# A change to a kernel

A Trainium2 kernel in raw Bass. Each change is traced through the code before it is run; then its result is given, and at the end why.

## The inputs

From the reference program:

~~~python
kernel_name = 'mk_xattn_ffn_d1_seqx_r8_abd9f0'
~~~

The reference program's inputs, by name, type and shape:

~~~text
x: float32 [16, 64, 256]
ctx_2048: float32 [16, 64, 256]
L0_xattn_Wi: float32 [768, 16]
L0_xattn_bi: float32 [16]
L0_xattn_Wf: float32 [768, 16]
L0_xattn_bf: float32 [16]
L0_xattn_ln_scale: float32 [256]
L0_ffn_w1: float32 [1024, 256]
L0_ffn_w2: float32 [1024, 256]
L0_ffn_w3: float32 [256, 1024]
~~~

## The kernel

This version passes the check below.

~~~python
from contextlib import ExitStack
import numpy as np
import concourse.bass as bass
from concourse import mybir
from concourse.alu_op_type import AluOpType as ALU
F32 = mybir.dt.float32
BF16 = mybir.dt.bfloat16
F16 = mybir.dt.float16
ACT = mybir.ActivationFunctionType
X = mybir.AxisListType.X
P = 128
B, S, E = 16, 64, 256
H, DH = 16, 16
FF = 4 * E
TOK = B * S
TILES = TOK // P
BPT = P // S
JE = E // P
JF = FF // P
PAIRS = H // 2
HALF = TILES // 2
CHUNKS = 2 * PAIRS
DV = DH + 1
PR = 2 * DV
GC = 2 * H
PIECES = 3
NG = HALF * H
KG = 4
GR = KG * DH
QH = 32
QUARTERS = TOK * H // (S * BPT * QH)
NEG = -1e30
LN_EPS, HEAD_EPS, RMS_EPS, Q_EPS = 1e-5, 1e-6, 1e-6, 1e-5
QMAX = 127.0
ROUND16 = 1536.0
ROUND32 = 12582912.0
LAG = 3
def constants():
    same = (np.arange(P)[:, None] // S) == (np.arange(P)[None, :] // S)
    tri = (same & (np.arange(P)[:, None] <= np.arange(P)[None, :])).astype(np.float32)
    own_rows = np.stack([(np.arange(P) // DH % KG == h) for h in range(KG)], 1).astype(np.float32)
    cf = np.concatenate([np.eye(P, dtype=np.float32), tri, -tri, own_rows], 1)
    cb = np.zeros((P, 2 * P + S + QH), np.float32)
    for h in range(2):
        cb[np.arange(S), h * S + np.arange(S)] = 1.0
    cb[:, P:2 * P] = np.eye(P)
    cb[:S, 2 * P:2 * P + S] = np.where(np.arange(S)[None, :] < np.arange(S)[:, None], NEG, 0.0)
    for p in range(PIECES):
        cb[p * QH:(p + 1) * QH, 2 * P + S:] = np.eye(QH)
    return cf, cb.astype(mybir.dt.np(BF16)), np.eye(P, dtype=np.float16)
def build(nc, x, ctxT, vpair, wgate, bgate, lnw, w1T, w2T, w3T, cf, cb, ch, out):
    x_v = x.rearrange("(t p) e -> p t e", p=P)
    out_v = out.rearrange("(t p) e -> p t e", p=P)
    ctx = ExitStack()
    with ctx:
        def sb(name, shape, dt=F32):
            return ctx.enter_context(nc.sbuf_tensor(name, shape, dt))
        def sem(name):
            return ctx.enter_context(nc.semaphore(name))
        bank = [ctx.enter_context(nc.psum_tensor(f"bank{i}", [P, 512], F32)) for i in range(8)]
        bank16 = [b[:, :].bitcast(F16) for b in bank]
        xs = sb("xs", [P, TILES, E])
        kT = sb("kT", [P, JE, TOK])
        vs = sb("vs", [P, B * PAIRS, DH])
        wg = sb("wg", [P, 3 * JE, GC])
        gbias = sb("gbias", [P, GC])
        lnb = sb("lnb", [P, E])
        w1f = sb("w1f", [P, JE * FF])
        w2f = sb("w2f", [P, JE * FF])
        w3f = sb("w3f", [P, JF * E])
        cfs = sb("cfs", [P, 3 * P + KG])
        cbs = sb("cbs", [P, 2 * P + S + QH], BF16)
        id16 = sb("id16", [P, P], F16)
        ident, tri, ntri = (cfs[:, i * P:(i + 1) * P] for i in range(3))
        own_rows = cfs[:, 3 * P:3 * P + KG]
        mask_lhsT, identb = cbs[:, 0:P], cbs[:, P:2 * P]
        mask_row = cbs[:, 2 * P:2 * P + S]
        head_of_row = cbs[:, 2 * P + S:]
        st = sb("st", [P, TILES, 6])
        mv = sb("mv", [P, TILES, 2])
        sd = sb("sd", [P, TILES])
        rstd = sb("rstd", [P, TILES])
        q = sb("q", [P, TILES, E])
        qT = sb("qT", [P, JE, TOK])
        wkv = sb("wkv", [P, JE, GC])
        ga = sb("ga", [P, 2, TILES, H])
        nabs = sb("nabs", [P, TILES, H])
        eab = sb("eab", [P, TILES, H])
        l1p = sb("l1p", [P, TILES, H])
        lf = sb("lf", [P, TILES, H])
        gm = sb("gm", [P, P])
        mx = sb("mx", [P, P])
        nfm = sb("nfm", [P, P])
        res = sb("res", [P, P])
        parts = sb("parts", [P, PIECES, P], BF16)
        mrows = sb("mrows", [P, QUARTERS, P], BF16)
        sel = sb("sel", [P, 2, PAIRS, P], BF16)
        gT = sb("gT", [P, PAIRS, TILES, BPT])
        warm = sb("warm", [P, 512], BF16)
        floor = sb("floor", [P, TILES * H])
        kbd = sb("kbd", [P, JE, KG, TOK])
        vsum = sb("vsum", [P, B * PAIRS])
        vbd = sb("vbd", [P, B * PAIRS, PR])
        D = sb("D", [P, 3, 512])
        C = sb("C", [P, 2, 512])
        hs = sb("hs", [P, NG, DV])
        sq = sb("sq", [P, NG, DH])
        sm = sb("sm", [P, 10, NG])
        hn = sb("hn", [P, NG, DH])
        hl = sb("hl", [P, HALF, E])
        x1 = sb("x1", [P, TILES, E])
        ts = sb("ts", [P, 12, TILES])
        xq = sb("xq", [P, TILES, E], F16)
        xqT = sb("xqT", [P, TILES, JE * P], BF16)
        wabs = sb("wabs", [P, 6])
        wsum = sb("wsum", [P, 3])
        wall = sb("wall", [P, 3])
        wmean = sb("wmean", [P, 3])
        wscale = sb("wscale", [P, 3])
        w1q = sb("w1q", [P, JE, FF], BF16)
        w2q = sb("w2q", [P, JE, FF], BF16)
        w3q = sb("w3q", [P, JF, E], BF16)
        wtmp = vs[:, :, :].rearrange("p n d -> p (n d)")
        minus_one = sb("minus_one", [P, 1])
        nhalf = sb("nhalf", [P, HALF])
        sil = D
        hb = kbd[:, 0, :, :]
        hsq = sq[:, :, :].rearrange("p n d -> p (n d)")
        fs = sb("fs", [P, 8, TILES])
        hq = sb("hq", [P, 2, FF], F16)
        hqT = sb("hqT", [P, 2, FF], BF16)
        otmp = C[:, :, E:]
        ob = C[:, :, 0:E]
        names = """ld_x0 ld_x1 ld_c ld_wg ld_k0 ld_k1 ld_gb ld_v ld_ln ld_w1 ld_w2 ld_w3 st_out0 st_out1
            dve_chain pool_chain act_chain warm_ready var_ready sd_ready q_ready qT_ready kbd0_ready kbd1_ready
            wkv_ready gates_ready nabs_ready l1p_ready lf_ready gF_ready parts_ready nfm_ready
            nfmT_ready floor_ready vzero_ready vbd_ready sel_ready gT_laid gT_ready mrows_laid mrows_ready
            L_ready Lg_ready D_ready qk_ready C_ready cv_done h_evac sq_ready w_ready sw_ready hn_ready
            x1_ready z_ready centred ra_ready qx_ready xq_ready xT_ready xqT_ready c_ready
            wabs_ready wmean_ready wq_laid wq_ready
            up_done sil_ready h_ready am_ready ss_ready rn_ready qs_ready hq_ready hT_ready
            hqT_even hqT_odd down_done os_ready o_scaled out_ready""".split()
        s = {n: sem(n) for n in names}
        block = ctx.enter_context(nc.Block())
        def pairs_of(c):
            bh = c // PAIRS
            for tl in range(HALF):
                for b2 in range(BPT):
                    yield tl, b2, bh * HALF + tl
        @block.sync
        def _(sp):
            for half in range(2):
                ht = slice(half * HALF, (half + 1) * HALF)
                sp.dma_start(xs[:, ht, :], x_v[:, ht, :]).then_inc(s[f"ld_x{half}"], 16)
                tok = slice(half * HALF * P, (half + 1) * HALF * P)
                sp.dma_start(kT[:, :, tok], ctxT.rearrange("(j p) n -> p j n", p=P)[:, :, tok]
                             ).then_inc(s[f"ld_k{half}"], 16)
            sp.dma_start(vs[:, :, :], vpair.rearrange("p (n d) -> p n d", d=DH)).then_inc(s["ld_v"], 16)
            sp.dma_start(lnb[:, :], lnw.partition_broadcast(P)).then_inc(s["ld_ln"], 16)
            sp.dma_start(id16[:, :], ch).then_inc(s["ld_ln"], 16)
            for wf, wT, name in ((w1f, w1T, "ld_w1"), (w2f, w2T, "ld_w2"), (w3f, w3T, "ld_w3")):
                j = wT.shape[0] // P
                sp.dma_start(wf[:, :].rearrange("p (j n) -> p j n", j=j),
                             wT.rearrange("(j p) n -> p j n", p=P)).then_inc(s[name], 16)
            for t in range(TILES):
                sp.wait_ge(s["out_ready"], t + 1)
                sp.dma_start(out_v[:, t, :], ob[:, t % 2, :]).then_inc(s[f"st_out{t % 2}"], 16)
            for i in range(2):
                sp.wait_ge(s[f"st_out{i}"], 16 * TILES // 2)
        @block.gpsimd
        def _(pool):
            chain = [0]
            def link(ins):
                chain[0] += 1
                ins.then_inc(s["pool_chain"], 1)
                pool.wait_ge(s["pool_chain"], chain[0])
            g = nc.gpsimd
            link(g.memset(vbd[:, :, :], 0.0))
            link(g.memset(nhalf[:, :], -0.5))
            link(g.memset(minus_one[:, :], -1.0))
            for h in range(2):
                g.memset(vbd[h * S:(h + 1) * S, :, h * DV + DH], 1.0).then_inc(s["vzero_ready"], 1)
                pool.wait_ge(s["vzero_ready"], h + 1)
            pool.wait_ge(s["ld_wg"], 16)
            g.tensor_tensor(wkv[:, :, :], wg[:, JE:2 * JE, :], wg[:, 2 * JE:, :], ALU.add).then_inc(s["wkv_ready"], 1)
            g.memset(mrows[:, :, :], 0.0).then_inc(s["sel_ready"], 1)
            pool.wait_ge(s["ld_c"], 32)
            g.tensor_scalar(sel[:, :, :, :].rearrange("p a b (h t) -> p (a b h) t", h=2),
                            head_of_row.unsqueeze(2).to_broadcast([P, QH, S]), 1.0, 0.0, ALU.mult, ALU.add
                            ).then_inc(s["sel_ready"], 1)
            pool.wait_ge(s["ld_k0"], 16)
            pool.wait_ge(s["ld_k1"], 16)
            for h in range(KG):
                g.tensor_scalar(kbd[:, 1, h, :], kT[:, 1, :], own_rows[:, h:h + 1], 0.0, ALU.mult, ALU.add
                                ).then_inc(s["kbd1_ready"], 1)
            pool.wait_ge(s["vbd_ready"], 2)
            for n, (wf, wq) in enumerate(((w1f, w1q), (w2f, w2q), (w3f, w3q))):
                pool.wait_ge(s["wabs_ready"], 2 * n + 2)
                link(g.tensor_tensor(wsum[:, n:n + 1], wabs[:, 2 * n:2 * n + 1], wabs[:, 2 * n + 1:2 * n + 2], ALU.add))
                link(g.partition_all_reduce(wall[:, n:n + 1], wsum[:, n:n + 1], P, bass.bass_isa.ReduceOp.add))
                g.tensor_scalar(wmean[:, n:n + 1], wall[:, n:n + 1], 1.0 / (E * FF), Q_EPS, ALU.mult, ALU.max
                                ).then_inc(s["wmean_ready"], 1)
                pool.wait_ge(s["wmean_ready"], n + 1)
                link(g.tensor_tensor(wscale[:, n:n + 1], wmean[:, n:n + 1], minus_one[:, :], ALU.pow))
                link(g.tensor_scalar(wtmp, wf[:, :], wscale[:, n:n + 1], ROUND32, ALU.mult, ALU.add))
                g.tensor_scalar(wq[:, :, :].rearrange("p a b -> p (a b)"), wtmp, 1.0, -ROUND32,
                                ALU.mult, ALU.add).then_inc(s["wq_laid"], 1)
                pool.wait_ge(s["wq_laid"], n + 1)
            pool.wait_ge(s["ld_ln"], 32)
            def x1_of(bh):
                pool.wait_ge(s["hn_ready"], bh + 1)
                hv = hn[:, :, :].rearrange("p (t h) d -> p t (h d)", t=HALF)
                link(g.tensor_tensor(hl[:, :, :], hv, lnb[:, :].unsqueeze(1).to_broadcast([P, HALF, E]), ALU.mult))
                ht = slice(bh * HALF, (bh + 1) * HALF)
                g.tensor_tensor(x1[:, ht, :], hl[:, :, :], xs[:, ht, :], ALU.add).then_inc(s["x1_ready"], 1)
            def centre_x(bh):
                ht = slice(bh * HALF, (bh + 1) * HALF)
                pool.wait_ge(s["z_ready"], bh + 1)
                for t in range(bh * HALF, (bh + 1) * HALF):
                    last = g.tensor_scalar(q[:, t, :], x1[:, t, :], 1.0, ts[:, 11, t:t + 1], ALU.mult, ALU.add)
                last.then_inc(s["centred"], 1)
                g.tensor_tensor(ts[:, 2, ht], ts[:, 1, ht], nhalf[:, :], ALU.pow).then_inc(s["ra_ready"], 1)
            def quantise_x(bh):
                pool.wait_ge(s["qx_ready"], bh + 1)
                for t in range(bh * HALF, (bh + 1) * HALF):
                    last = g.tensor_scalar(xq[:, t, :], q[:, t, :], ts[:, 6, t:t + 1], ROUND16, ALU.mult, ALU.add)
                last.then_inc(s["xT_ready"], 1)
            x1_of(0)
            centre_x(0)
            quantise_x(0)
            x1_of(1)
            def inverse_rms(t):
                pool.wait_ge(s["ss_ready"], t + 1)
                pool.wait_ge(s["c_ready"], t // HALF + 1)
                link(g.tensor_scalar(fs[:, 1, t:t + 1], fs[:, 0, t:t + 1], ts[:, 9, t:t + 1], RMS_EPS,
                                     ALU.mult, ALU.add))
                link(g.tensor_tensor(fs[:, 2, t:t + 1], fs[:, 1, t:t + 1], nhalf[:, 0:1], ALU.pow))
                g.tensor_tensor(fs[:, 3, t:t + 1], fs[:, 2, t:t + 1], ts[:, 8, t:t + 1], ALU.mult
                                ).then_inc(s["rn_ready"], 1)
            def quantise_h(t):
                pool.wait_ge(s["qs_ready"], t + 1)
                if t >= 2:
                    pool.wait_ge(s["hT_ready"], t - 1)
                g.tensor_scalar(hq[:, t % 2, :], hb[:, t % 4, :], fs[:, 6, t:t + 1], ROUND16, ALU.mult, ALU.add
                                ).then_inc(s["hq_ready"], 1)
            def add_residual(t):
                pool.wait_ge(s["o_scaled"], t + 1)
                if t >= 2:
                    pool.wait_ge(s[f"st_out{t % 2}"], 16 * (t // 2))
                g.tensor_tensor(ob[:, t % 2, :], otmp[:, t % 2, :], x1[:, t, :], ALU.add).then_inc(s["out_ready"], 1)
            for i in range(TILES + LAG):
                if i < TILES:
                    inverse_rms(i)
                if 1 <= i <= TILES:
                    quantise_h(i - 1)
                if i == 1:
                    centre_x(1)
                if i == 2:
                    quantise_x(1)
                if i >= LAG:
                    add_residual(i - LAG)
        @block.scalar
        def _(act):
            a = nc.scalar
            act.dma_start(wg[:, :, :], wgate.rearrange("p (j g) -> p j g", g=GC)).then_inc(s["ld_wg"], 16)
            act.dma_start(cfs[:, :], cf).then_inc(s["ld_c"], 16)
            act.dma_start(cbs[:, :], cb).then_inc(s["ld_c"], 16)
            act.dma_start(gbias[:, :], bgate.partition_broadcast(P)).then_inc(s["ld_gb"], 16)
            def make_kbd(j, h):
                a.activation(kbd[:, j, h, :], kT[:, j, :], ACT.Copy, scale=own_rows[:, h:h + 1]
                             ).then_inc(s["kbd0_ready"], 1)
            def evacuate_qT(k):
                act.wait_ge(s["qT_ready"], k + 1)
                a.activation(qT[:, :, 2 * k * P:2 * (k + 1) * P].rearrange("p j (u c) -> p j u c", u=2),
                             bank[k][:, :].rearrange("p (u j c) -> p j u c", u=2, j=JE), ACT.Copy
                             ).then_inc(s["q_ready"], 1)
            for half in range(2):
                act.wait_ge(s["var_ready"], half + 1)
                a.activation(sd[:, half * HALF:(half + 1) * HALF], sd[:, half * HALF:(half + 1) * HALF], ACT.Sqrt
                             ).then_inc(s["sd_ready"], 1)
            act.wait_ge(s["sd_ready"], 2)
            a.activation(eab[:, 0, 0:1], sd[:, 0:1], ACT.Exp, scale=0.0).then_inc(s["act_chain"], 1)
            for k in range(TILES // 2):
                evacuate_qT(k)
            act.wait_ge(s["ld_k0"], 16)
            act.wait_ge(s["ld_k1"], 16)
            act.wait_ge(s["ld_c"], 32)
            make_kbd(0, 0)
            make_kbd(0, 1)
            make_kbd(0, 2)
            make_kbd(0, 3)
            act.wait_ge(s["act_chain"], 1)
            act.wait_ge(s["nabs_ready"], 1)
            a.activation(eab[:, :, :], nabs[:, :, :], ACT.Exp).then_inc(s["act_chain"], 1)
            act.wait_ge(s["act_chain"], 2)
            a.activation(l1p[:, :, :], eab[:, :, :], ACT.Ln, bias=1.0).then_inc(s["l1p_ready"], 1)
            def weight_sum(i):
                n, half = i // 2, i % 2
                wf = (w1f, w2f, w3f)[n]
                if half == 0:
                    act.wait_ge(s[("ld_w1", "ld_w2", "ld_w3")[n]], 16)
                if i:
                    act.wait_ge(s["wabs_ready"], i)
                w = wf.shape[1] // 2
                a.activation(sq[:, :, :].rearrange("p n d -> p (n d)"), wf[:, half * w:(half + 1) * w], ACT.Abs,
                             accum_out=wabs[:, i:i + 1]).then_inc(s["wabs_ready"], 1)
            def evacuate_heads(bh):
                act.wait_ge(s["cv_done"], PAIRS * (bh + 1))
                if bh:
                    act.wait_ge(s["hn_ready"], bh)
                for tl in range(HALF):
                    a.activation(hs[:, tl * H:(tl + 1) * H, :].rearrange("p n d -> p (n d)"),
                                 bank[4 + tl][:, 0:H * DV], ACT.Copy).then_inc(s["h_evac"], 1)
            def square_heads(bh):
                act.wait_ge(s["h_evac"], HALF * (bh + 1))
                if bh == 0:
                    act.wait_ge(s["wabs_ready"], 6)
                a.activation(sq[:, :, :], hs[:, :, 0:DH], ACT.Square).then_inc(s["sq_ready"], 1)
            def sqrt_heads(bh):
                act.wait_ge(s["w_ready"], bh + 1)
                a.activation(sm[:, 7, :], sm[:, 6, :], ACT.Sqrt).then_inc(s["sw_ready"], 1)
            def decay(c):
                act.wait_ge(s["Lg_ready"], c + 1)
                a.activation(D[:, c % 3, :], D[:, c % 3, :], ACT.Exp).then_inc(s["D_ready"], 1)
            for c in range(CHUNKS):
                if c == PAIRS + 2:
                    evacuate_heads(0)
                decay(c)
                if c == 0:
                    act.wait_ge(s["nfmT_ready"], 1)
                    a.activation(floor[:, :], bank[6][:, 0:P], ACT.Exp).then_inc(s["floor_ready"], 1)
                if 1 <= c <= 6:
                    weight_sum(c - 1)
                if c == PAIRS + 2:
                    square_heads(0)
                if c == PAIRS + 3:
                    sqrt_heads(0)
            evacuate_heads(1)
            square_heads(1)
            sqrt_heads(1)
            for i in range(TILES + LAG):
                t = i - LAG
                if t >= 0 and t % 2 == 0:
                    act.wait_ge(s["hT_ready"], t + 1)
                    if t >= 2:
                        act.wait_ge(s["down_done"], t - 1)
                    a.activation(hqT[:, t % 2, :], bank16[(4, 6)[t % 2]], ACT.Copy, bias=-ROUND16
                                 ).then_inc(s["hqT_even"], 1)
                if i < TILES:
                    act.wait_ge(s["c_ready"], i // HALF + 1)
                    for f in range(2):
                        act.wait_ge(s["up_done"], 2 * i + f + 1)
                        a.activation(sil[:, f, :], bank[2 * f][:, :], ACT.Silu, scale=ts[:, 7, i:i + 1]
                                     ).then_inc(s["sil_ready"], 1)
                    act.wait_ge(s["h_ready"], 2 * i + 2)
                    if i:
                        act.wait_ge(s["ss_ready"], i)
                    a.activation(hsq, hb[:, i % 4, :], ACT.Square, accum_out=fs[:, 0, i:i + 1]
                                 ).then_inc(s["ss_ready"], 1)
                if t >= 0:
                    act.wait_ge(s["down_done"], t + 1)
                    act.wait_ge(s["os_ready"], t + 1)
                    if t >= 2:
                        act.wait_ge(s["out_ready"], t - 1)
                    a.activation(otmp[:, t % 2, :], bank[7][:, 0:E], ACT.Copy, scale=ts[:, 10, t:t + 1]
                                 ).then_inc(s["o_scaled"], 1)
        @block.vector
        def _(dve):
            chain = [0]
            def link(ins):
                chain[0] += 1
                ins.then_inc(s["dve_chain"], 1)
                dve.wait_ge(s["dve_chain"], chain[0])
            v = nc.vector
            v.memset(warm[:, :], 0.0).then_inc(s["warm_ready"], 1)
            for half in range(2):
                dve.wait_ge(s[f"ld_x{half}"], 16)
                tiles = range(half * HALF, (half + 1) * HALF)
                for t in tiles:
                    last = v.bn_stats(st[:, t, :], xs[:, t, :])
                link(last)
                for t in tiles:
                    last = v.bn_aggr(mv[:, t, :], st[:, t, :])
                link(last)
                v.tensor_scalar(sd[:, half * HALF:(half + 1) * HALF], mv[:, half * HALF:(half + 1) * HALF, 1],
                                LN_EPS, None, ALU.add).then_inc(s["var_ready"], 1)
            for half in range(2):
                dve.wait_ge(s["sd_ready"], half + 1)
                link(v.reciprocal(rstd[:, half * HALF:(half + 1) * HALF], sd[:, half * HALF:(half + 1) * HALF]))
                for t in range(half * HALF, (half + 1) * HALF):
                    v.tensor_scalar(q[:, t, :], xs[:, t, :], mv[:, t, 0:1], rstd[:, t:t + 1],
                                    ALU.subtract, ALU.mult).then_inc(s["xq_ready"], 1)
            dve.wait_ge(s["ld_v"], 16)
            dve.wait_ge(s["vzero_ready"], 2)
            link(v.tensor_reduce(vsum[:, :], vs[:, :, :], X, ALU.add))
            link(v.tensor_scalar(vsum[:, :], vsum[:, :], 1.0 / DH, None, ALU.mult))
            for h in range(2):
                r = slice(h * S, (h + 1) * S)
                v.tensor_tensor(vbd[r, :, h * DV:h * DV + DH], vs[r, :, :],
                                vsum[r, :].unsqueeze(2).to_broadcast([S, B * PAIRS, DH]), ALU.subtract
                                ).then_inc(s["vbd_ready"], 1)
            dve.wait_ge(s["gates_ready"], 1)
            dve.wait_ge(s["ld_gb"], 16)
            for n in range(2):
                last = v.tensor_tensor(ga[:, n, :, :],
                                       bank[4][:, 0:TILES * GC].rearrange("p (t g) -> p t g", g=GC)[:, :, n * H:(n + 1) * H],
                                       gbias[:, n * H:(n + 1) * H].unsqueeze(1).to_broadcast([P, TILES, H]), ALU.add)
            link(last)
            fg = ga[:, 1, :, :]
            v.scalar_tensor_tensor(out=nabs[:, :, :], in0=fg, scalar=-1.0, in1=fg, op0=ALU.mult, op1=ALU.min
                                   ).then_inc(s["nabs_ready"], 1)
            dve.wait_ge(s["l1p_ready"], 1)
            v.scalar_tensor_tensor(out=lf[:, :, :], in0=fg, scalar=0.0, in1=l1p[:, :, :], op0=ALU.min,
                                   op1=ALU.subtract).then_inc(s["lf_ready"], 1)
            dve.wait_ge(s["gF_ready"], 1)
            link(v.tensor_copy(gm[:, :], bank[5][:, 0:P]))
            for b in range(BPT):
                c = slice(b * S, (b + 1) * S)
                last = v.tensor_tensor_scan(mx[:, c], gm[:, c], gm[:, c], -3e38, ALU.max, ALU.max)
            link(last)
            link(v.tensor_scalar(parts[:, 0, :], mx[:, :], -1.0, None, ALU.mult))
            v.scalar_tensor_tensor(out=nfm[:, :], in0=bank[5][:, P:2 * P], scalar=-1.0, in1=mx[:, :],
                                   op0=ALU.mult, op1=ALU.subtract).then_inc(s["nfm_ready"], 1)
            link(v.scalar_tensor_tensor(out=res[:, :], in0=mx[:, :], scalar=-1.0, in1=parts[:, 0, :],
                                        op0=ALU.mult, op1=ALU.subtract))
            link(v.tensor_copy(parts[:, 1, :], res[:, :]))
            v.tensor_tensor(parts[:, 2, :], res[:, :], parts[:, 1, :], ALU.subtract).then_inc(s["parts_ready"], 1)
            dve.wait_ge(s["gT_laid"], 1)
            v.tensor_copy(gT[:, :, :, :].rearrange("p h t b -> p b t h"),
                          bank[7][:, 0:P].rearrange("p (b t h) -> p b t h", b=BPT, t=TILES)
                          ).then_inc(s["gT_ready"], 1)
            dve.wait_ge(s["mrows_laid"], 1)
            dve.wait_ge(s["sel_ready"], 1)
            v.tensor_copy(mrows[0:PIECES * QH, :, :].rearrange("p q c -> p (q c)"), bank[4][0:PIECES * QH, :]
                          ).then_inc(s["mrows_ready"], 1)
            def normaliser(bh):
                dve.wait_ge(s["h_evac"], HALF * (bh + 1))
                dve.wait_ge(s["floor_ready"], 1)
                link(v.scalar_tensor_tensor(out=sm[:, 0, :], in0=hs[:, :, DH], scalar=-1.0, in1=hs[:, :, DH],
                                            op0=ALU.mult, op1=ALU.max))
                link(v.scalar_tensor_tensor(out=sm[:, 1, :], in0=sm[:, 0, :], scalar=DH ** -0.5,
                                            in1=floor[:, bh * NG:(bh + 1) * NG], op0=ALU.mult, op1=ALU.max))
                link(v.tensor_scalar(sm[:, 2, :], sm[:, 1, :], HEAD_EPS, DH ** 0.5, ALU.add, ALU.mult))
                link(v.reciprocal(sm[:, 3, :], sm[:, 2, :]))
                link(v.tensor_tensor(sm[:, 4, :], sm[:, 3, :], sm[:, 3, :], ALU.mult))
            def head_variance(bh):
                dve.wait_ge(s["sq_ready"], bh + 1)
                link(v.tensor_reduce(sm[:, 5, :], sq[:, :, :], X, ALU.add))
                link(v.tensor_tensor(sm[:, 5, :], sm[:, 5, :], sm[:, 4, :], ALU.mult))
                v.tensor_scalar(sm[:, 6, :], sm[:, 5, :], 1.0 / DH, HEAD_EPS, ALU.mult, ALU.add
                                ).then_inc(s["w_ready"], 1)
            def head_norm(bh):
                dve.wait_ge(s["sw_ready"], bh + 1)
                link(v.reciprocal(sm[:, 8, :], sm[:, 7, :]))
                link(v.tensor_tensor(sm[:, 9, :], sm[:, 8, :], sm[:, 3, :], ALU.mult))
                if bh:
                    dve.wait_ge(s["x1_ready"], bh)
                v.tensor_tensor(hn[:, :, :], hs[:, :, 0:DH], sm[:, 9, :].unsqueeze(2).to_broadcast([P, NG, DH]),
                                ALU.mult).then_inc(s["hn_ready"], 1)
            def statistics(bh):
                ht = slice(bh * HALF, (bh + 1) * HALF)
                dve.wait_ge(s["x1_ready"], bh + 1)
                for t in range(bh * HALF, (bh + 1) * HALF):
                    last = v.bn_stats(st[:, t, :], x1[:, t, :])
                link(last)
                for t in range(bh * HALF, (bh + 1) * HALF):
                    last = v.bn_aggr(mv[:, t, :], st[:, t, :])
                link(last)
                v.tensor_scalar(ts[:, 11, ht], mv[:, ht, 0], -1.0, None, ALU.mult)
                v.tensor_scalar(ts[:, 1, ht], mv[:, ht, 1], 1.0 + RMS_EPS, RMS_EPS * LN_EPS, ALU.mult, ALU.add
                                ).then_inc(s["z_ready"], 1)
            def factors_x(bh):
                ht = slice(bh * HALF, (bh + 1) * HALF)
                dve.wait_ge(s["centred"], bh + 1)
                link(v.tensor_reduce(ts[:, 0, ht], q[:, ht, :], X, ALU.max, apply_absolute_value=True))
                dve.wait_ge(s["ra_ready"], bh + 1)
                link(v.tensor_tensor(ts[:, 3, ht], ts[:, 0, ht], ts[:, 2, ht], ALU.mult))
                link(v.tensor_scalar(ts[:, 4, ht], ts[:, 3, ht], Q_EPS, None, ALU.max))
                link(v.reciprocal(ts[:, 5, ht], ts[:, 4, ht]))
                v.scalar_tensor_tensor(out=ts[:, 6, ht], in0=ts[:, 5, ht], scalar=QMAX, in1=ts[:, 2, ht],
                                       op0=ALU.mult, op1=ALU.mult).then_inc(s["qx_ready"], 1)
                dve.wait_ge(s["wmean_ready"], 2)
                v.tensor_scalar(ts[:, 7, ht], ts[:, 4, ht], wmean[:, 0:1], 1.0 / QMAX, ALU.mult, ALU.mult)
                link(v.tensor_scalar(ts[:, 8, ht], ts[:, 4, ht], wmean[:, 1:2], 1.0 / QMAX, ALU.mult, ALU.mult))
                v.scalar_tensor_tensor(out=ts[:, 9, ht], in0=ts[:, 8, ht], scalar=1.0 / FF, in1=ts[:, 8, ht],
                                       op0=ALU.mult, op1=ALU.mult).then_inc(s["c_ready"], 1)
            def clip_weights(n):
                wq = (w1q, w2q, w3q)[n][:, :, :].rearrange("p a b -> p (a b)")
                dve.wait_ge(s["wq_laid"], n + 1)
                v.tensor_scalar(wq, wq, 1.0, -1.0, ALU.min, ALU.max).then_inc(s["wq_ready"], 1)
            def evacuate_xT(bh):
                dve.wait_ge(s["xqT_ready"], 2 * bh + 1)
                bk = bank16[0] if bh == 0 else bank16[5]
                v.tensor_scalar(xqT[:, bh * HALF:(bh + 1) * HALF, :].rearrange("p t c -> p (t c)"), bk,
                                ROUND16, None, ALU.subtract).then_inc(s["xqT_ready"], 1)
            def add_g(c):
                hp, bh = c % PAIRS, c // PAIRS
                dve.wait_ge(s["L_ready"], c + 1)
                if c >= 3:
                    dve.wait_ge(s["C_ready"], c - 2)
                g_col = gT[:, hp, bh * HALF:(bh + 1) * HALF, :].rearrange("p t b -> p (t b)")
                v.tensor_tensor(D[:, c % 3, :].rearrange("p (n c) -> p n c", c=S),
                                bank[c % 2][:, :].rearrange("p (n c) -> p n c", c=S),
                                g_col.unsqueeze(2).to_broadcast([P, HALF * BPT, S]), ALU.add
                                ).then_inc(s["Lg_ready"], 1)
            dve.wait_ge(s["gT_ready"], 1)
            add_g(0)
            add_g(1)
            for c in range(CHUNKS):
                dve.wait_ge(s["D_ready"], c + 1)
                dve.wait_ge(s["qk_ready"], c + 1)
                if c >= 2:
                    dve.wait_ge(s["cv_done"], c - 1)
                v.tensor_tensor(C[:, c % 2, :], bank[2 + c % 2][:, :], D[:, c % 3, :], ALU.mult
                                ).then_inc(s["C_ready"], 1)
                if c + 2 < CHUNKS:
                    add_g(c + 2)
                if c in (3, 5, 7):
                    clip_weights(c // 2 - 1)
                if c == PAIRS:
                    normaliser(0)
                if c == PAIRS + 1:
                    head_variance(0)
                if c == PAIRS + 2:
                    head_norm(0)
                if c == PAIRS + 5:
                    statistics(0)
                if c == PAIRS + 6:
                    factors_x(0)
            evacuate_xT(0)
            normaliser(1)
            head_variance(1)
            head_norm(1)
            def clip_maximum(t):
                dve.wait_ge(s["rn_ready"], t + 1)
                return v.tensor_scalar(fs[:, 5, t:t + 1], fs[:, 4, t:t + 1], fs[:, 3, t:t + 1], Q_EPS,
                                       ALU.mult, ALU.max)
            def scales(t):
                ins = v.reciprocal(fs[:, 7, t:t + 1], fs[:, 5, t:t + 1])
                dve.wait_ge(s["wmean_ready"], 3)
                v.tensor_scalar(ts[:, 10, t:t + 1], fs[:, 5, t:t + 1], wmean[:, 2:3], 1.0 / QMAX,
                                ALU.mult, ALU.mult).then_inc(s["os_ready"], 1)
                link(ins)
                v.tensor_scalar(fs[:, 6, t:t + 1], fs[:, 7, t:t + 1], fs[:, 3, t:t + 1], QMAX,
                                ALU.mult, ALU.mult).then_inc(s["qs_ready"], 1)
            for i in range(TILES + LAG):
                t = i - LAG
                if t >= 0 and t % 2:
                    dve.wait_ge(s["hT_ready"], t + 1)
                    if t >= 2:
                        dve.wait_ge(s["down_done"], t - 1)
                    v.tensor_scalar(hqT[:, t % 2, :], bank16[(4, 6)[t % 2]], ROUND16, None, ALU.subtract
                                    ).then_inc(s["hqT_odd"], 1)
                if i < TILES:
                    if i >= 4:
                        dve.wait_ge(s["hq_ready"], i - 3)
                    for f in range(2):
                        dve.wait_ge(s["sil_ready"], 2 * i + f + 1)
                        v.tensor_tensor(hb[:, i % 4, f * 512:(f + 1) * 512], bank[2 * f + 1][:, :], sil[:, f, :],
                                        ALU.mult).then_inc(s["h_ready"], 1)
                if 1 <= i <= TILES:
                    ins = clip_maximum(i - 1)
                if i < TILES:
                    dve.wait_ge(s["h_ready"], 2 * i + 2)
                    link(v.tensor_reduce(fs[:, 4, i:i + 1], hb[:, i % 4, :], X, ALU.max, apply_absolute_value=True))
                if 1 <= i <= TILES:
                    if i == TILES:
                        link(ins)
                    scales(i - 1)
                if i == 1:
                    statistics(1)
                if i == 2:
                    factors_x(1)
                if i == 3:
                    evacuate_xT(1)
        @block.tensor
        def _(pe):
            mm, tr = nc.tensor.matmul, nc.tensor.transpose
            def keep_warm(n, b=7):
                for _ in range(n):
                    mm(bank[b][:, :], warm[:, 0:P], warm[:, :], start=True, stop=True)
            pe.wait_ge(s["warm_ready"], 1)
            keep_warm(18)
            pe.wait_ge(s["wkv_ready"], 1)
            for t in range(TILES):
                if t % HALF == 0:
                    pe.wait_ge(s[f"ld_k{t // HALF}"], 16)
                for j in range(JE):
                    mm(bank[4][:, t * GC:(t + 1) * GC], kT[:, j, t * P:(t + 1) * P], wkv[:, j, :],
                       start=(t == 0 and j == 0), stop=False, skip_group_check=True)
                keep_warm(1)
            pe.wait_ge(s["ld_c"], 32)
            for u in range(TILES // 2 + 1):
                if u < TILES // 2:
                    for t in (2 * u, 2 * u + 1):
                        pe.wait_ge(s["xq_ready"], t + 1)
                        for j in range(JE):
                            o = (t % 2) * JE * P + j * P
                            last = tr(bank[t // 2][:, o:o + P], q[:, t, j * P:(j + 1) * P], ident)
                    last.then_inc(s["qT_ready"], 1)
                    keep_warm(2)
                if u:
                    pe.wait_ge(s["q_ready"], u)
                    for t in (2 * u - 2, 2 * u - 1):
                        for j in range(JE):
                            last = mm(bank[4][:, t * GC:(t + 1) * GC], qT[:, j, t * P:(t + 1) * P], wg[:, j, :],
                                      start=False, stop=(t == TILES - 1 and j == JE - 1), skip_group_check=True)
            last.then_inc(s["gates_ready"], 1)
            def scores(c):
                if c >= 2:
                    pe.wait_ge(s["C_ready"], c - 1)
                hp = c % PAIRS
                j, r = 2 * hp * DH // P, 2 * hp * DH % P // GR * GR
                for n, (tl, b2, tile) in enumerate(pairs_of(c)):
                    tok = slice(tile * P + b2 * S, tile * P + (b2 + 1) * S)
                    for h in range(2):
                        last = mm(bank[2 + c % 2][h * S:(h + 1) * S, n * S:(n + 1) * S], kbd[r:r + GR, j, (2 * hp + h) % KG, tok],
                                  qT[r:r + GR, j, tok], start=True, stop=True)
                last.then_inc(s["qk_ready"], 1)
            def log_decay(c):
                if c >= 2:
                    pe.wait_ge(s["Lg_ready"], c - 1)
                hp, bh = c % PAIRS, c // PAIRS
                mm(bank[c % 2][:, :].rearrange("p (n c) -> p n c", c=S), mask_lhsT,
                   mask_row.unsqueeze(1).to_broadcast([P, HALF * BPT, S]), start=True, stop=False,
                   skip_group_check=True)
                for tl in range(HALF):
                    tile = bh * HALF + tl
                    last = mm(bank[c % 2][:, tl * P:(tl + 1) * P], sel[:, tile % 2, hp, :], mrows[:, tile // 2, :],
                              start=False, stop=(tl == HALF - 1), skip_group_check=True)
                last.then_inc(s["L_ready"], 1)
            def weighted_values(c):
                pe.wait_ge(s["C_ready"], c + 1)
                hp = c % PAIRS
                for n, (tl, b2, tile) in enumerate(pairs_of(c)):
                    if c >= PAIRS and b2 == 0 and c == PAIRS:
                        pe.wait_ge(s["h_evac"], tl + 1)
                    vcol = (tile * BPT + b2) * PAIRS + hp
                    last = mm(bank[4 + tl][b2 * S:(b2 + 1) * S, hp * PR:(hp + 1) * PR], C[:, c % 2, n * S:(n + 1) * S],
                              vbd[:, vcol, :], start=True, stop=True)
                last.then_inc(s["cv_done"], 1)
            def transpose_x(bh):
                pe.wait_ge(s["xT_ready"], bh + 1)
                bk = bank16[0] if bh == 0 else bank16[5]
                if bh == 0:
                    pe.wait_ge(s["Lg_ready"], CHUNKS)
                    pe.wait_ge(s["ld_ln"], 32)
                else:
                    pe.wait_ge(s["h_evac"], 2 * HALF)
                for t in range(HALF):
                    for j in range(JE):
                        o = (t * JE + j) * P
                        last = tr(bk[:, o:o + P], xq[:, bh * HALF + t, j * P:(j + 1) * P], id16[:, :])
                last.then_inc(s["xqT_ready"], 1)
            pe.wait_ge(s["kbd0_ready"], 2)
            scores(0)
            keep_warm(6)
            pe.wait_ge(s["lf_ready"], 1)
            mm(bank[5][:, 0:P], ga[:, 0, :, :], ident, start=True, stop=False, skip_group_check=True)
            mm(bank[5][:, 0:P], lf[:, :, :], ntri, start=False, stop=True, skip_group_check=True)
            mm(bank[5][:, P:2 * P], lf[:, :, :], tri, start=True, stop=True, skip_group_check=True
               ).then_inc(s["gF_ready"], 1)
            pe.wait_ge(s["kbd0_ready"], KG)
            scores(1)
            keep_warm(3)
            pe.wait_ge(s["nfm_ready"], 1)
            for b in range(BPT):
                for h in range(2):
                    last = mm(bank[7][h * S:(h + 1) * S, b * S:(b + 1) * S], gm[:, b * S:(b + 1) * S], ident[:, h::2],
                              start=True, stop=True)
            last.then_inc(s["gT_laid"], 1)
            tr(bank[6][:, 0:P], nfm[:, :], ident).then_inc(s["nfmT_ready"], 1)
            keep_warm(2, 5)
            pe.wait_ge(s["parts_ready"], 1)
            for q4 in range(QUARTERS):
                for p in range(PIECES):
                    last = mm(bank[4][p * QH:(p + 1) * QH, q4 * P:(q4 + 1) * P], identb[:, q4 * QH:(q4 + 1) * QH],
                              parts[:, p, :], start=True, stop=True)
            last.then_inc(s["mrows_laid"], 1)
            keep_warm(4, 5)
            pe.wait_ge(s["sel_ready"], 2)
            pe.wait_ge(s["mrows_ready"], 1)
            log_decay(0)
            log_decay(1)
            pe.wait_ge(s["vbd_ready"], 2)
            for c in range(CHUNKS):
                if c + 2 < CHUNKS:
                    log_decay(c + 2)
                if c == 3:
                    pe.wait_ge(s["kbd1_ready"], KG)
                if 1 <= c < CHUNKS - 1:
                    scores(c + 1)
                if c == 0:
                    keep_warm(3, 5)
                    pe.wait_ge(s["floor_ready"], 1)
                    pe.wait_ge(s["gT_ready"], 1)
                if c == CHUNKS - 1:
                    transpose_x(0)
                weighted_values(c)
            for i in range(TILES + LAG):
                t = i - LAG
                if t >= 0:
                    pe.wait_ge(s["hq_ready"], t + 1)
                    if t < 2:
                        pe.wait_ge(s["h_evac"], 2 * HALF)
                    else:
                        pe.wait_ge(s[("hqT_even", "hqT_odd")[t % 2]], t // 2)
                    for k in range(JF):
                        last = tr(bank16[(4, 6)[t % 2]][:, k * P:(k + 1) * P], hq[:, t % 2, k * P:(k + 1) * P], id16[:, :])
                    last.then_inc(s["hT_ready"], 1)
                if i < TILES:
                    if i % HALF == 0:
                        pe.wait_ge(s["xqT_ready"], 2 * (i // HALF) + 2)
                    for f in range(2):
                        if i == 0:
                            pe.wait_ge(s["C_ready"], CHUNKS)
                            pe.wait_ge(s["wq_ready"], 2)
                        else:
                            pe.wait_ge(s["h_ready"], 2 * (i - 1) + f + 1)
                        for n, w in enumerate((w1q, w2q)):
                            for j in range(JE):
                                last = mm(bank[2 * f + n][:, :], xqT[:, i, j * P:(j + 1) * P],
                                          w[:, j, f * 512:(f + 1) * 512], start=(j == 0), stop=(j == JE - 1))
                        last.then_inc(s["up_done"], 1)
                if i == 3:
                    transpose_x(1)
                if t >= 0:
                    pe.wait_ge(s[("hqT_even", "hqT_odd")[t % 2]], t // 2 + 1)
                    if t == 0:
                        pe.wait_ge(s["wq_ready"], 3)
                    else:
                        pe.wait_ge(s["o_scaled"], t)
                    for k in range(JF):
                        last = mm(bank[7][:, 0:E], hqT[:, t % 2, k * P:(k + 1) * P], w3q[:, k, :],
                                  start=(k == 0), stop=(k == JF - 1))
                    last.then_inc(s["down_done"], 1)
def kernel(x, ctx_2048, L0_xattn_Wi, L0_xattn_bi, L0_xattn_Wf, L0_xattn_bf, L0_xattn_ln_scale,
           L0_ffn_w1, L0_ffn_w2, L0_ffn_w3):
    import concourse.bacc as bacc
    from concourse.bass_utils import run_bass_kernel_spmd
    x, c = np.asarray(x), np.asarray(ctx_2048)
    cf, cb, ch = constants()
    arrays = {
        "x": x.reshape(TOK, E),
        "ctxT": c.reshape(TOK, E).T,
        "vpair": c.reshape(B, S, PAIRS, 2, DH).transpose(3, 1, 0, 2, 4).reshape(P, B * PAIRS * DH),
        "wgate": np.concatenate([np.asarray(L0_xattn_Wi), np.asarray(L0_xattn_Wf)], 1
                                ).reshape(3 * JE, P, GC).transpose(1, 0, 2).reshape(P, 3 * JE * GC),
        "bgate": np.concatenate([np.asarray(L0_xattn_bi), np.asarray(L0_xattn_bf)]),
        "lnw": np.asarray(L0_xattn_ln_scale),
        "w1T": np.asarray(L0_ffn_w1).T,
        "w2T": np.asarray(L0_ffn_w2).T,
        "w3T": np.asarray(L0_ffn_w3).T,
        "cf": cf, "cb": cb, "ch": ch,
    }
    arrays = {n: np.ascontiguousarray(a) for n, a in arrays.items()}
    nc = bacc.Bacc("TRN2", target_bir_lowering=False, num_devices=1)
    args = [nc.dram_tensor(n, a.shape, mybir.dt.from_np(a.dtype), kind="ExternalInput").ap()
            for n, a in arrays.items()]
    out = nc.dram_tensor("out", (TOK, E), F32, kind="ExternalOutput").ap()
    build(nc, *args, out)
    r = run_bass_kernel_spmd(nc, [arrays], core_ids=[0])
    return r.results[0]["out"].reshape(B, S, E)
~~~

## The check

Each version is built for the chip and then run in the instruction-level simulator with its race detector on. The run must end, and the outputs must be finite and agree with the reference within bounds. A version can fail by a data race, a semaphore race, a deadlock, NaN or inf, wrong values, a read of memory that it has not written, or a refusal by the build. The simulator fills memory that was never written with NaN and refuses most reads of bytes that still belong to an earlier tile.

## Change 1, to the kernel above

~~~diff
--- before.py
+++ after.py
@@ -134,7 +134,7 @@
         names = """ld_x0 ld_x1 ld_c ld_wg ld_k0 ld_k1 ld_gb ld_v ld_ln ld_w1 ld_w2 ld_w3 st_out0 st_out1
             dve_chain pool_chain act_chain warm_ready var_ready sd_ready q_ready qT_ready kbd0_ready kbd1_ready
             wkv_ready gates_ready nabs_ready l1p_ready lf_ready gF_ready parts_ready nfm_ready
-            nfmT_ready floor_ready vzero_ready vbd_ready sel_ready gT_laid gT_ready mrows_laid mrows_ready
+            nfmT_ready floor_ready vzero_ready vmean_ready vbd0_ready vbd1_ready sel_ready gT_laid gT_ready mrows_laid mrows_ready
             L_ready Lg_ready D_ready qk_ready C_ready cv_done h_evac sq_ready w_ready sw_ready hn_ready
             x1_ready z_ready centred ra_ready qx_ready xq_ready xT_ready xqT_ready c_ready
             wabs_ready wmean_ready wq_laid wq_ready
@@ -193,7 +193,12 @@
             for h in range(KG):
                 g.tensor_scalar(kbd[:, 1, h, :], kT[:, 1, :], own_rows[:, h:h + 1], 0.0, ALU.mult, ALU.add
                                 ).then_inc(s["kbd1_ready"], 1)
-            pool.wait_ge(s["vbd_ready"], 2)
+            pool.wait_ge(s["vmean_ready"], 1)
+            pool.wait_ge(s["kbd1_ready"], KG)
+            g.tensor_tensor(vbd[S:, :, DV:DV + DH], vs[S:, :, :], vsum[S:, :].unsqueeze(2).to_broadcast([S, B * PAIRS, DH]),
+                            ALU.subtract).then_inc(s["vbd1_ready"], 1)
+            pool.wait_ge(s["vbd0_ready"], 1)
+            pool.wait_ge(s["vbd1_ready"], 1)
             for n, (wf, wq) in enumerate(((w1f, w1q), (w2f, w2q), (w3f, w3q))):
                 pool.wait_ge(s["wabs_ready"], 2 * n + 2)
                 link(g.tensor_tensor(wsum[:, n:n + 1], wabs[:, 2 * n:2 * n + 1], wabs[:, 2 * n + 1:2 * n + 2], ALU.add))
@@ -266,8 +271,8 @@
             act.dma_start(cfs[:, :], cf).then_inc(s["ld_c"], 16)
             act.dma_start(cbs[:, :], cb).then_inc(s["ld_c"], 16)
             act.dma_start(gbias[:, :], bgate.partition_broadcast(P)).then_inc(s["ld_gb"], 16)
-            def make_kbd(j, h):
-                a.activation(kbd[:, j, h, :], kT[:, j, :], ACT.Copy, scale=own_rows[:, h:h + 1]
+            def make_kbd(h):
+                a.activation(kbd[:, 0, h, :], kT[:, 0, :], ACT.Copy, scale=own_rows[:, h:h + 1]
                              ).then_inc(s["kbd0_ready"], 1)
             def evacuate_qT(k):
                 act.wait_ge(s["qT_ready"], k + 1)
@@ -280,15 +285,15 @@
                              ).then_inc(s["sd_ready"], 1)
             act.wait_ge(s["sd_ready"], 2)
             a.activation(eab[:, 0, 0:1], sd[:, 0:1], ACT.Exp, scale=0.0).then_inc(s["act_chain"], 1)
+            act.wait_ge(s["ld_c"], 32)
+            act.wait_ge(s["ld_k0"], 16)
+            act.wait_ge(s["ld_k1"], 16)
+            make_kbd(0)
+            make_kbd(1)
             for k in range(TILES // 2):
                 evacuate_qT(k)
-            act.wait_ge(s["ld_k0"], 16)
-            act.wait_ge(s["ld_k1"], 16)
-            act.wait_ge(s["ld_c"], 32)
-            make_kbd(0, 0)
-            make_kbd(0, 1)
-            make_kbd(0, 2)
-            make_kbd(0, 3)
+            make_kbd(2)
+            make_kbd(3)
             act.wait_ge(s["act_chain"], 1)
             act.wait_ge(s["nabs_ready"], 1)
             a.activation(eab[:, :, :], nabs[:, :, :], ACT.Exp).then_inc(s["act_chain"], 1)
@@ -373,7 +378,7 @@
                 dve.wait_ge(s["dve_chain"], chain[0])
             v = nc.vector
             v.memset(warm[:, :], 0.0).then_inc(s["warm_ready"], 1)
-            for half in range(2):
+            def token_statistics(half):
                 dve.wait_ge(s[f"ld_x{half}"], 16)
                 tiles = range(half * HALF, (half + 1) * HALF)
                 for t in tiles:
@@ -384,21 +389,23 @@
                 link(last)
                 v.tensor_scalar(sd[:, half * HALF:(half + 1) * HALF], mv[:, half * HALF:(half + 1) * HALF, 1],
                                 LN_EPS, None, ALU.add).then_inc(s["var_ready"], 1)
-            for half in range(2):
+            def layer_norm(half):
                 dve.wait_ge(s["sd_ready"], half + 1)
                 link(v.reciprocal(rstd[:, half * HALF:(half + 1) * HALF], sd[:, half * HALF:(half + 1) * HALF]))
                 for t in range(half * HALF, (half + 1) * HALF):
                     v.tensor_scalar(q[:, t, :], xs[:, t, :], mv[:, t, 0:1], rstd[:, t:t + 1],
                                     ALU.subtract, ALU.mult).then_inc(s["xq_ready"], 1)
+            token_statistics(0)
+            layer_norm(0)
+            token_statistics(1)
+            layer_norm(1)
             dve.wait_ge(s["ld_v"], 16)
             dve.wait_ge(s["vzero_ready"], 2)
             link(v.tensor_reduce(vsum[:, :], vs[:, :, :], X, ALU.add))
-            link(v.tensor_scalar(vsum[:, :], vsum[:, :], 1.0 / DH, None, ALU.mult))
-            for h in range(2):
-                r = slice(h * S, (h + 1) * S)
-                v.tensor_tensor(vbd[r, :, h * DV:h * DV + DH], vs[r, :, :],
-                                vsum[r, :].unsqueeze(2).to_broadcast([S, B * PAIRS, DH]), ALU.subtract
-                                ).then_inc(s["vbd_ready"], 1)
+            v.tensor_scalar(vsum[:, :], vsum[:, :], 1.0 / DH, None, ALU.mult).then_inc(s["vmean_ready"], 1)
+            dve.wait_ge(s["vmean_ready"], 1)
+            v.tensor_tensor(vbd[0:S, :, 0:DH], vs[0:S, :, :], vsum[0:S, :].unsqueeze(2).to_broadcast([S, B * PAIRS, DH]),
+                            ALU.subtract).then_inc(s["vbd0_ready"], 1)
             dve.wait_ge(s["gates_ready"], 1)
             dve.wait_ge(s["ld_gb"], 16)
             for n in range(2):
@@ -515,8 +522,8 @@
                                 ).then_inc(s["C_ready"], 1)
                 if c + 2 < CHUNKS:
                     add_g(c + 2)
-                if c in (3, 5, 7):
-                    clip_weights(c // 2 - 1)
+                if c in (4, 7, 13):
+                    clip_weights((4, 7, 13).index(c))
                 if c == PAIRS:
                     normaliser(0)
                 if c == PAIRS + 1:
@@ -682,7 +689,8 @@
             pe.wait_ge(s["mrows_ready"], 1)
             log_decay(0)
             log_decay(1)
-            pe.wait_ge(s["vbd_ready"], 2)
+            pe.wait_ge(s["vbd0_ready"], 1)
+            pe.wait_ge(s["vbd1_ready"], 1)
             for c in range(CHUNKS):
                 if c + 2 < CHUNKS:
                     log_decay(c + 2)
~~~

### Trace

1. Hunks in order.
 - Names: `vbd_ready` goes; `vmean_ready`, `vbd0_ready`, `vbd1_ready` come in.
 - Pool: the wait on `vbd_ready` becomes waits on `vmean_ready` 1 and `kbd1_ready` 4, a new subtract into `vbd[64:128, :, 17:33]`, then waits on both new vbd semaphores.
 - ACT: `make_kbd` loses its `j` argument. Heads 0 and 1 are built before the four `evacuate_qT`, heads 2 and 3 after, and the load waits move up.
 - DVE: statistics and layer norm become functions called as stats 0, norm 0, stats 1, norm 1 (`st`, `mv`, `sd`, `rstd`, `q`).
 - DVE: the `vsum` scaling increments `vmean_ready`; only `vbd[0:64, :, 0:16]` is written there.
 - DVE: the clips move from c = 3, 5, 7 to c = 4, 7, 13.
 - PE: the wait on `vbd_ready` 2 becomes two waits.

2. Names. The passing code used `vbd_ready` in three places: the Pool wait, the DVE increment and the PE wait. All three are replaced, so no lookup fails in `s`. The list grows by two names. `make_kbd(0)` to `make_kbd(3)` match the new one-argument signature, and the body fixes j = 0, as all four old calls did.

3. New Pool operand shapes. `vs[S:, :, :]` is [64, 128, 16], `vsum[S:, :]` broadcast is [64, 128, 16], and `vbd[S:, :, DV:DV + DH]` is columns 17 to 32 of 34, also [64, 128, 16]. All are fp32 in SBUF and start at partition 64; GpSimd touches no PSUM here. The old h = 1 trip wrote `h * DV : h * DV + DH` = 17:33 on rows 64:128, the same bytes. The DVE half writes 0:16 on rows 0:64, the old h = 0 trip.

4. Are the zeros and ones in `vbd` complete before the new writes? The full memset is under `link`, which waits on `pool_chain`. The ones go to column 16 of rows 0:64 and column 33 of rows 64:128, each followed by a `vzero_ready` wait. Neither subtract covers those columns. Pool has passed `vzero_ready` 2 itself, and DVE waits for 2 as well. Closed.

5. Does Pool read `vs` and `vsum` after they are written? Pool has no wait on `ld_v`. Its wait is `pool.wait_ge(s["vmean_ready"], 1)`, and the incrementing DVE instruction follows `dve.wait_ge(s["ld_v"], 16)` and the linked reduce. The increment sits on the scaling instruction itself, so it marks completion. Both the load and the mean are therefore ordered before the Pool read. The two halves of `vbd` lie on disjoint partitions, and both engines only read `vs` and `vsum` at that point.

6. The DVE scaling is no longer under `link`. Is its read-after-write still guarded? The Trainium skill's VectorE page says DRAIN does not make a same-engine read-after-write safe. The line `dve.wait_ge(s["vmean_ready"], 1)` precedes the subtract, and that semaphore has exactly one increment in the kernel. Guarded, with no ambiguous increment.

7. `wtmp` is `vs` under another name, so this is the dangerous overlap. Pool's first write to `wtmp` comes inside the n = 0 trip. Before it, `vbd0_ready` 1 proves the DVE subtract has finished reading `vs`, and `vbd1_ready` 1 proves the same for Pool's own subtract across all cores. The DVE reduce finished before `vmean_ready`. All three readers of `vs` are ordered ahead of the overwrite.

8. PE reads both row halves of `vbd` in `weighted_values`. It waits for `vbd0_ready` 1 and `vbd1_ready` 1 before the chunk loop. `vbd1_ready` also carries the memsets, since Pool waited for them before issuing. Closed.

9. Can Pool's new waits form a cycle? `kbd1_ready` 4 comes from Pool's own four preceding instructions; PE's wait on the same value at c = 3 is unaffected. `vmean_ready` needs DVE past `layer_norm(1)`, which needs ACT's square roots and the x loads. It also needs `vzero_ready` 2, issued by Pool long before. `sel_ready`, needed later by DVE and PE, is also earlier on Pool. `vbd0_ready` needs nothing from Pool beyond that. No cycle.

10. DVE's new interleaving. Stats 0 gives `var_ready` 1; ACT waits for 1, takes the root of `sd[:, 0:4]` and gives `sd_ready` 1. DVE `layer_norm(0)` waits for 1, links the reciprocal and writes q tiles 0 to 3 (`xq_ready` 1 to 4). Stats 1 gives `var_ready` 2, ACT gives `sd_ready` 2, norm 1 gives `xq_ready` 8. Neither side waits for a later value. Stats 1 touches tiles 4 to 7 of `st`, `mv` and `sd`, while norm 0 reads tiles 0 to 3 of `mv` and `rstd`, so the ranges are disjoint. `dve_chain` keeps matching, because `chain[0]` advances in issue order. `last` is local to each function and also set before `link(last)`.

11. ACT order against PE. ACT now waits for `ld_c` 32, `ld_k0`, `ld_k1` before evacuating. Those are DMAs issued at the head of the ACT and SP queues with no dependence on PE. PE at u = 1 waits for `q_ready` 1, which is only delayed. At u = 4 it has `q_ready` 4.

12. Did `kbd0_ready` 2 formerly imply that `qT` and banks 2 and 3 were evacuated, and does anything rely on it? `scores(0)` writes bank 2 and reads `qT` tiles 0 to 3. PE's own `pe.wait_ge(s["q_ready"], u)` reached 4 in the gate loop, so all four banks and all of `qT` are clear before that. `scores(0)` reads heads 0 and 1 of `kbd[:, 0]`, built by increments 1 and 2; `scores(1)` reads heads 2 and 3 after `kbd0_ready` 4. The count still maps to the right heads.

13. Clip timing. `clip_weights(n)` waits for `wq_laid` n+1, and Pool needs `wabs_ready` 2n+2 first.
 - n = 0 needs ACT chunk 2, hence `Lg_ready` 3, from `add_g(2)` at DVE c = 0; the clip is at c = 4.
 - n = 1 needs ACT chunk 4, `Lg_ready` 5, from c = 2; the clip is at c = 7.
 - n = 2 needs ACT chunk 6, `Lg_ready` 7, from c = 4; the clip is at c = 13.
 None waits on work behind itself. `(4, 7, 13).index(c)` gives 0, 1, 2.

14. Does the late third clip break c = 13, where `statistics(0)` also runs? The clip comes first and waits for `wq_laid` 3. Pool reaches `x1_of(0)` only after laying all three weights and needs `hn_ready` 1 from DVE c = 10. Pool never waits on `wq_ready`, so no loop arises. PE's `wq_ready` 2 and 3 are waited for after its chunk loop, and the clips still increment in order n = 0, 1, 2, so value 2 means `w1q` and `w2q`.

15. Weighing. Arithmetic is the same as before, with half a subtract moved to GpSimd in fp32. The riskiest new access is Pool's read of `vs` followed by its reuse as `wtmp`, closed by `vmean_ready` before and by `vbd0_ready` with `vbd1_ready` after. No step left a fault open; the forecast is that the version passes.

Verdict before the run: it passes the check (chance of passing: 95 in 100).

### Result

The version passed the check.

## Why change 1 passed

A near version failed with a data race:

~~~text
RaceCondition: Serialization hazard (Pool instruction with Q7 core 4 reading SBUF partitions 64-79 then Pool instruction with Q7 core 0 reading SBUF partitions 64-79): the earlier instruction is Pool instruction #17 and engine Pool is only synchronized with Pool instructions through #9 when the current instruction issues; two Q7 cores both reading, or both writing, the same 16 SBUF partitions at the same time can corrupt data and hang the Pool engine (seen on trn2 hardware). Make the Pool engine wait for the earlier instruction's completion before it issues the current one.
Earlier instruction:
[cut]
~~~

From that version to this one:

~~~diff
--- before.py
+++ after.py
@@ -195,4 +195,5 @@
                                 ).then_inc(s["kbd1_ready"], 1)
             pool.wait_ge(s["vmean_ready"], 1)
+            pool.wait_ge(s["kbd1_ready"], KG)
             g.tensor_tensor(vbd[S:, :, DV:DV + DH], vs[S:, :, :], vsum[S:, :].unsqueeze(2).to_broadcast([S, B * PAIRS, DH]),
                             ALU.subtract).then_inc(s["vbd1_ready"], 1)
~~~

The delicate place is the new Pool subtract on `vbd[S:, :, DV:DV + DH]`, `vs[S:, :, :]` and `vsum[S:, :]`. Its operands start at partition 64. Q7 cores are counted from an operand's start partition, so core 0 reads partitions 64-79 here. The four preceding `kbd[:, 1, h, :]` instructions read `kT[:, 1, :]` from partition 0, so there core 4 reads 64-79. Pool program order does not hold core 0 back while core 4 finishes.

The line that keeps this right is `pool.wait_ge(s["kbd1_ready"], KG)`, placed directly before the subtract. Pool alone increments `kbd1_ready`, once in each of the KG = 4 trips, so 4 means all four have completed on all their cores.

The near version differs by that one line and stopped with core 4 and then core 0 reading partitions 64-79. The message puts Pool as synchronized only through #9, with #17 outstanding. The earlier instruction's text is cut; #17 is likely a `kbd` instruction, and the later one likely the subtract. `vmean_ready` comes from DVE and proves nothing about those Pool instructions.

The rule comes from the message. On the far side, `pool.wait_ge(s["vbd1_ready"], 1)` finishes the shifted subtract before Pool returns to operands at partition 0. Before the change this subtract ran on DVE, so Pool had no such pair there.

The trace in hindsight. The forecast was right, but its stated main risk was not the one the near run exposes. Step 3 noted that the operands "start at partition 64" without drawing the shifted core map. Step 9 treated `kbd1_ready` 4 only as a possible cycle and did not ask what the wait protects. Step 15 ranked the reuse of `vs` as `wtmp` highest; that risk is real and its waits do close it. Steps 5 to 7 settle data order, and steps 9 to 14 the waits and counts; the pass agrees with them. The pass also settles, for the checker, the core overlap that no step raised. A chip run is not shown.

To carry over. When work moved to Pool has operands starting at a different partition from the neighbouring Pool instructions, map the Q7 cores from each start partition and check for a wait on the earlier Pool instructions' own completion, both before and after; a wait on another engine's data does not by itself supply it.
